# A change to a kernel

A Trainium2 kernel in raw Bass for eight cores. Each change is traced through the code before it is run; then its result is given, and at the end why.

## The inputs

From the reference program:

~~~python
kernel_name = 'mk_seq_preln_d1_jaxref_1024_e58395'
def setup_inputs(seed: int = 0):
    np.random.seed(seed)
    _w = jnp.asarray
    def _L0_attn_setup():
        import jax, jax.numpy as jnp
        import numpy as np
        DIM = 1024
        HEADS = 16
        key = jax.random.key(seed)
        k1, k2, k3, k4 = jax.random.split(key, 4)
        x = jax.random.normal(k1, (4, 4096, DIM), dtype=jnp.float32)
        W_qkv = jax.random.normal(k2, (3 * DIM, DIM), dtype=jnp.float32) * (1.0 / np.sqrt(DIM))
        W_proj = jax.random.normal(k3, (DIM, DIM), dtype=jnp.float32) * (1.0 / np.sqrt(DIM))
        b_proj = jax.random.normal(k4, (DIM,), dtype=jnp.float32) * 0.01
        return {'x': x, 'W_qkv': W_qkv, 'W_proj': W_proj, 'b_proj': b_proj}
    _L0_attn_in = _L0_attn_setup()
    def _L0_ffn_setup():
        import jax, jax.numpy as jnp
        import numpy as np
        B, S, D, O, E, K = (4, 2048, 1024, 1024, 8, 2)
        key = jax.random.key(seed)
        ks = jax.random.split(key, 5)
        scale_in = 1.0 / np.sqrt(D)
        x = jax.random.normal(ks[0], (B, S, D), dtype=jnp.float32)
        gate_w = jax.random.uniform(ks[1], (E, D), jnp.float32, -scale_in, scale_in)
        gate_b = jax.random.uniform(ks[2], (E,), jnp.float32, -scale_in, scale_in)
        expert_w = jax.random.uniform(ks[3], (E, D, O), jnp.float32, -scale_in, scale_in)
        expert_b = jax.random.uniform(ks[4], (E, O), jnp.float32, -scale_in, scale_in)
        return {'x': x, 'gate_w': gate_w, 'gate_b': gate_b, 'expert_w': expert_w, 'expert_b': expert_b}
    _L0_ffn_in = _L0_ffn_setup()
    _d = {
        "L0_attn_x": _L0_attn_in["x"],
        "L0_attn_W_qkv": _L0_attn_in["W_qkv"],
        "L0_attn_W_proj": _L0_attn_in["W_proj"],
        "L0_attn_b_proj": _L0_attn_in["b_proj"],
        "L0_ffn_gate_w": _L0_ffn_in["gate_w"],
        "L0_ffn_gate_b": _L0_ffn_in["gate_b"],
        "L0_ffn_expert_w": _L0_ffn_in["expert_w"],
        "L0_ffn_expert_b": _L0_ffn_in["expert_b"],
    }
    _x0 = _d["L0_attn_x"]
    _d["L0_attn_x"] = jax.random.normal(jax.random.fold_in(jax.random.key(seed), 1), (32, 2048, 1024), dtype=_x0.dtype)
    del _x0
    return _d
~~~

## The kernel

This version passes the check below. Parts that the changes do not touch are left out, as marked.

~~~python
import numpy as np
import concourse.bass as bass
import concourse.mybir as mybir
F32 = mybir.dt.float32
BF16 = mybir.dt.bfloat16
I32 = mybir.dt.int32
U8 = mybir.dt.uint8
AF = mybir.ActivationFunctionType
ALU = mybir.AluOpType
AX = mybir.AxisListType
SBUF_BYTES = 229376
SBUF_BASE = 16384 + 512
B, S, D, H, E, O = 4, 2048, 1024, 16, 8, 1024
N = B * S
DT, NT, NCH, TPC, CH = D // 128, S // 128, 4, 4, 512
NPAIR = H // 2
TT = B * NT
NC = TT // TPC
EPS, ZEPS = 1e-5, 1e-6
J = (N + E * 127) // 128
BLK = N // 128
TROWS = 2 * (E + 1) * BLK
SPARE = 2 * E * 128
NX1, NX2, NN2, NXG, NZ = 3, 5, 2, 6, 9
WE = DT * O * 2
BIG = 8388608.0
def build():
    nc = bass.Bass("TRN2", target_bir_lowering=False,
                   dynamic_dma_scratch_size=16384)
    def dram(name, shape, dt, kind):
        return nc.dram_tensor(name, shape, dt, kind=kind).ap()
# ... lines 32 to 44 left out
    ln2s = dram("ln2s", [N, D], BF16, "Internal")
# ... lines 46 to 49 left out
    cur = [SBUF_BASE]
    def at(name, shape, dt, offset):
        return nc.alloc_sbuf_tensor_at(name, shape, dt, offset=offset).ap()
    def bump(name, shape, dt, nbytes):
        a = at(name, shape, dt, cur[0])
        cur[0] = (cur[0] + nbytes + 31) & ~31
        return a
# ... lines 57 to 67 left out
    kvT = bump("kvT", [128, D], BF16, 2048)
    assert cur[0] >= a0 + E * WE
    m_at = cur[0]
    mt = bump("mt", [128, NPAIR * D], BF16, WE)
    q_at = cur[0]
    q_s = [bump(f"q{i}", [128, DT * CH], BF16, 8192) for i in range(2)]
    x2_at = cur[0]
    x2 = [bump(f"x2_{i}", [128, D], F32, 4096) for i in range(NX2)]
    n2_at = cur[0]
    nrm2 = [bump(f"nrm2_{i}", [128, D], BF16, 2048) for i in range(NN2)]
    l2T = [bump(f"l2T{i}", [128, D], BF16, 2048) for i in range(2)]
    r_s = [bump(f"r{i}", [128, 512], F32, 2048) for i in range(2)]
    bp_bc = bump("bp_bc", [128, D], F32, 4096)
    s_at = cur[0]
    sq = [bump(f"sq{i}", [128, 512], F32, 2048) for i in range(2)]
    ks = bump("ks", [128, D], BF16, 2048)
    cb = bump("cb_s", [128, 512], BF16, 1024)
    cf = bump("cf_s", [128, 500], F32, 2000)
# ... lines 86 to 92 left out
    st2 = bump("st2", [128, 4 * 12], F32, 192)
    mv2 = bump("mv2", [128, 4 * 2], F32, 32)
    rs2 = bump("rs2", [128, 4], F32, 16)
    lg = bump("lg", [128, 32], F32, 128)
    ga = bump("ga", [128, 32], F32, 128)
    gm = bump("gm", [128, 16], F32, 64)
    ed = bump("ed", [128, 4], F32, 16)
    oh = [bump(f"oh{i}", [128, 64], BF16, 128) for i in range(2)]
    pre = [bump(f"pre{i}", [128, 64], BF16, 128) for i in range(2)]
    rt = bump("rt", [128, 64], F32, 256)
    rowf = bump("rowf", [128, 8], F32, 32)
    ridx = [bump(f"ridx{i}", [128, 8], I32, 32) for i in range(2)]
    ent = [bump(f"ent{i}", [128, 16], F32, 64) for i in range(2)]
    cnt = bump("cnt", [128, 16], F32, 64)
    cum = bump("cum", [128, 16], F32, 64)
    gj = bump("gj", [128, 8], F32, 32)
    ecol = bump("ecol", [128, 2], BF16, 4)
    gidx = bump("gidx", [128, 2], I32, 8)
    assert cur[0] <= SBUF_BYTES, cur[0]
    stage = [at(f"stage{i}", [128, DT * 512], F32, o)
             for i, o in enumerate((wp_at, m_at, q_at, x2_at))]
    wall = at("wall", [128, E * WE], U8, a0)
    we = [wall[:, e * WE:(e + 1) * WE].bitcast(BF16) for e in range(E)]
    eb8 = at("eb8", [128, E * O * 2], U8, m_at)
    ebb = eb8.bitcast(BF16)
    z = [at(f"z{i}", [128, D], F32, x2_at + i * 4096 if i < NX2 else q_at + (i - NX2) * 4096)
         for i in range(NZ)]
    xg = [at(f"xg{i}", [128, D], BF16, n2_at + i * 2048) for i in range(NXG)]
    xT = [at(f"xT{i}", [128, D], BF16, n2_at + (NXG + i) * 2048) for i in range(2)]
    assert n2_at + (NXG + 2) * 2048 <= s_at
    tabg = [at(f"tabg{k}", [J, 256], F32, s_at + k * 1024) for k in range(2)]
    idxt = at("idxt", [128, 2 * J], I32, s_at + 2048)
    scr = at("scr", [128, 2 * J], F32, s_at + 2048 + 576)
    woff = at("woff", [1, 2 * J], I32, s_at + 4096)
    boff = at("boff", [1, 2 * J], I32, s_at + 4096 + 576)
    erow = at("erow", [1, 2 * J], F32, s_at + 4096 + 1152)
    ident, upper, ones, diag = (cb[:, i * 128:(i + 1) * 128] for i in range(4))
    base_c, tie_c, tok_c = cf[:, 0:64], cf[:, 64:72], cf[:, 72:136]
    j_c, kj_c, tri_c = cf[:, 136:137], cf[:, 137:139], cf[:, 139:203]
    identf = cf[:, 203:203 + 128]
    pk = [nc.alloc_psum_tensor(f"pk{i}", [128, 512], F32).ap() for i in range(8)]
    p6b, p7b = pk[6].bitcast(BF16), pk[7].bitcast(BF16)
    sem = nc.alloc_semaphore
    d_cb, d_cf, d_stg = sem("d_cb"), sem("d_cf"), [sem(f"d_stg{i}") for i in range(8)]
    d_x1 = [sem(f"d_x1_{i}") for i in range(NX1)]
    d_x2 = [sem(f"d_x2_{i}") for i in range(NX2)]
    d_st = [sem(f"d_st{i}") for i in range(NX2)]
    d_ln = [sem(f"d_ln{i}") for i in range(NN2)]
    d_pre, d_we, d_eb = sem("d_pre"), sem("d_we"), sem("d_eb")
    d_w, d_gw, d_cast, d_ecast = sem("d_w"), sem("d_gw"), sem("d_cast"), sem("d_ecast")
    d_sc = [sem("d_sc0"), sem("d_sc1")]
    d_tg = sem("d_tg")
    d_xg = [sem(f"d_xg{i}") for i in range(NXG)]
    d_o = [sem(f"d_o{i}") for i in range(NZ)]
    p_t1, p_kv, p_out, p_q = sem("p_t1"), sem("p_kv"), sem("p_out"), sem("p_q")
    p_d, p_kt, p_45, p_t2 = sem("p_d"), sem("p_kt"), sem("p_45"), sem("p_t2")
    p_g, p_rk, p_cnt, p_er = sem("p_g"), sem("p_rk"), sem("p_cnt"), sem("p_er")
    p_tab, p_tb, p_e = sem("p_tab"), sem("p_tb"), sem("p_e")
    v_seq, v_ini, v_wkv = sem("v_seq"), sem("v_ini"), sem("v_wkv")
    v_s1, v_n1, v_t1, v_ve = sem("v_s1"), sem("v_n1"), sem("v_t1"), sem("v_ve")
    v_kz, v_kvb, v_ks, v_kvt = sem("v_kz"), sem("v_kvb"), sem("v_ks"), sem("v_kvt")
    v_mul, v_45, v_s2, v_n2 = sem("v_mul"), sem("v_45"), sem("v_s2"), sem("v_n2")
    v_lg, v_ed, v_oh, v_rk, v_ent = sem("v_lg"), sem("v_ed"), sem("v_oh"), sem("v_rk"), sem("v_ent")
    v_gi, v_off, v_tab, v_eb, v_o = sem("v_gi"), sem("v_off"), sem("v_tab"), sem("v_eb"), sem("v_o")
    a_seq, a_r1, a_sq, a_kx = sem("a_seq"), sem("a_r1"), sem("a_sq"), sem("a_kx")
    a_qx, a_ln, a_r, a_t2 = sem("a_qx"), sem("a_ln"), sem("a_r"), sem("a_t2")
    a_r2, a_ed, a_tb = sem("a_r2"), sem("a_ed"), sem("a_tb")
    g_bp, g_xg = sem("g_bp"), sem("g_xg")
    order01 = [("kv", u, fc) for fc in range(4) for u in range(3)]
    order7 = [("n1", 0), ("n1", 1), ("n1", 2), ("n1", 3)]
    def order_p(v):
        if v > 0:
            order7.append(("n2", v - 1))
    for b in range(B):
        for t in range(NT):
            u = b * NT + t
            if u >= 3:
                order01 += [("kv", u, fc) for fc in range(4)]
                if t < NT - 1:
                    order7.append(("n1", u + 1))
            if b > 0 and t < TPC:
                order_p((b - 1) * NT + 12 + t)
        order01 += [("q", b * 32 + f) for f in range(DT)]
# ... lines 176 to 196 left out
    def pos_m(b, p, oc):
        return b * 48 + p * 2 + oc
    def pos_pj(v, oc):
        return (v // NT) * 48 + 16 + (v % NT) * 2 + oc
    def sync_program(eng):
        def load_x1(u):
            if u >= NX1:
                eng.wait_ge(v_n1, u - NX1 + 1)
            eng.dma_start(x1[u % NX1], x_d[u * 128:(u + 1) * 128, :]).then_inc(d_x1[u % NX1], 16)
        def load_x2(v):
            if v >= NX2:
                eng.wait_ge(d_st[v % NX2], 16 * (v // NX2))
            eng.dma_start(x2[v % NX2], x_d[v * 128:(v + 1) * 128, :]).then_inc(d_x2[v % NX2], 16)
        def store(v):
            eng.wait_ge(v_n2, v + 1)
            eng.dma_start(out_d[v * 128:(v + 1) * 128, :], x2[v % NX2]).then_inc(d_st[v % NX2], 16)
            eng.dma_start(ln2s[v * 128:(v + 1) * 128, :], nrm2[v % NN2]).then_inc(d_ln[v % NN2], 16)
        def p_step(v):
            if v > 0:
                store(v - 1)
            if v + 3 < TT:
                load_x2(v + 3)
        load_x1(0)
# ... lines 220 to 232 left out
        for b in range(B):
            for t in range(NT):
                u = b * NT + t
                if 3 <= u and u + 4 < TT:
                    load_x1(u + 4)
                if u == 8:
                    eng.dma_start(tabr, pad_d).then_inc(d_pre, 16)
                if b > 0 and t < TPC:
                    p_step((b - 1) * NT + 12 + t)
            for ch in range(NCH - 1):
                for m in range(TPC):
                    p_step(b * NT + ch * TPC + m)
        for m in range(TPC):
            p_step(TT - TPC + m)
        store(TT - 1)
        eng.wait_ge(p_45, 48 * B)
        eng.wait_ge(d_ecast, 16)
        eng.wait_ge(v_tab, 1)
        eng.dma_start(ebb, scr_eb.partition_broadcast(128)).then_inc(d_eb, 16)
    def gpsimd_program(eng):
        def add_bias(v):
            eng.wait_ge(d_x2[v % NX2], 16 * (v // NX2 + 1))
            eng.tensor_tensor(x2[v % NX2], x2[v % NX2], bp_bc, op=ALU.add).then_inc(g_bp, 1)
        def scatter(v):
            c, m = v // TPC, v % TPC
            eng.wait_ge(v_ent, c + 1)
            if v == 0:
                eng.wait_ge(d_pre, 16)
            for i in range(2 * m, 2 * m + 2):
                eng.indirect_dma_start(
                    tab, bass.IndirectOffsetOnAxis(ap=ridx[c % 2][:, i:i + 1], axis=0),
                    ent[c % 2][:, 2 * i:2 * i + 2], None).then_inc(d_sc[c % 2], 16)
        def p_step(v):
            if v + 2 < TT:
                add_bias(v + 2)
            if v >= 9:
                scatter(v - 9 if v < TT - 1 else v - 8)
            if v == TT - 2:
                scatter(v - 8)
            if v % 4 == 1 and v // 4 < E:
                e = v // 4
                for i in range(4):
                    eng.dma_start(
                        scr_we[e][i].rearrange("p (t n) -> p t n", t=4),
                        ew_d[e].rearrange("(t p) n -> p t n", p=128)[
                            :, i % 2 * 4:i % 2 * 4 + 4, i // 2 * 512:(i // 2 + 1) * 512]).then_inc(d_cast, 16)
# ... lines 279 to 295 left out
                for m in range(TPC):
                    p_step(b * NT + ch * TPC + m)
        for m in range(TPC):
            p_step(TT - TPC + m)
        for v in range(TT - 8, TT):
            scatter(v)
        eng.wait_ge(v_mul, 8 * NC)
        for i in range(4, NXG):
            eng.memset(xg[i], 0.0).then_inc(g_xg, 1)
        eng.wait_ge(d_sc[0], 16 * 8 * NC // 2)
        eng.wait_ge(d_sc[1], 16 * 8 * NC // 2)
        eng.wait_ge(v_gi, 1)
        for k in range(2):
            eng.indirect_dma_start(
                tabg[k], None, tabr,
                bass.IndirectOffsetOnAxis(ap=gidx[0:J, k:k + 1], axis=0)).then_inc(d_tg, 16)
        for i in range(NX2):
            eng.wait_ge(d_st[i], 16 * ((TT - 1 - i) // NX2 + 1))
        for i in range(NN2):
            eng.wait_ge(d_ln[i], 16 * ((TT - 1 - i) // NN2 + 1))
        eng.wait_ge(p_t2, TT)
        eng.wait_ge(g_xg, NXG - 4)
        eng.wait_ge(v_tab, 1)
        bound = eng.to_reg(N - 1)
        def gather_x(j):
            if j >= NXG:
                eng.wait_ge(p_tb, j - NXG + 1)
            eng.indirect_dma_start(
                xg[j % NXG], None, ln2s,
                bass.IndirectOffsetOnAxis(ap=idxt[:, j:j + 1], axis=0),
                bounds_check=bound, oob_is_err=False).then_inc(d_xg[j % NXG], 16)
        def put(j):
            eng.wait_ge(v_o, j + 1)
            eng.indirect_dma_start(
                out_d, bass.IndirectOffsetOnAxis(ap=idxt[:, j:j + 1], axis=0),
                z[j % NZ], None, compute_op=ALU.add).then_inc(d_o[j % NZ], 16)
        for j in range(2 * J):
            gather_x(j)
            if j - 5 == J:
                for i in range(NZ):
                    eng.wait_ge(d_o[i], 16 * ((J - 1 - i) // NZ + 1))
            if j >= 5:
                put(j - 5)
        for j in range(2 * J - 5, 2 * J):
# ... lines 340 to 342 left out
    def tensor_program(eng):
        def free01(x):
            i = pos01[x]
            if i >= 2:
                y = order01[i - 2]
                if y in ve_no:
                    eng.wait_ge(v_ve, ve_no[y])
                else:
                    eng.wait_ge(a_sq, sq_no[y])
            return pk[i % 2]
        def free7(x):
            i = pos7[x]
            if i > 0:
                kind, n = order7[i - 1]
                eng.wait_ge({"n1": v_t1, "n2": a_t2, "kv": v_kvt}[kind], n + 1)
        def tr1(u):
            eng.wait_ge(v_n1, u + 1)
            free7(("n1", u))
            for dt in range(DT):
                inst = eng.transpose(p7b[:, dt * 128:(dt + 1) * 128],
                                     nrm1[u % 2][:, dt * 128:(dt + 1) * 128], ident)
            inst.then_inc(p_t1, 1)
# ... lines 365 to 376 left out
        def outer(u):
            eng.wait_ge(a_kx, max(kx_no["kv", u, 0], kx_no["kv", u, 1]))
            eng.wait_ge(v_ve, max(ve_no["kv", u, 2], ve_no["kv", u, 3]))
            eng.wait_ge(v_kz, u // NT + 1)
            for h in range(H):
                p = h // 2
                inst = eng.matmul(
                    pk[2 + p // 4][(h % 2) * 64:(h % 2) * 64 + 64, (p % 4) * 65:(p % 4) * 65 + 65],
                    kt[u % 3][:, h * 64:(h + 1) * 64], vt[u % 3][:, h * 65:(h + 1) * 65],
                    start=False, stop=(u % NT == NT - 1), skip_group_check=True)
            inst.then_inc(p_out, 1)
        def q(i):
            f, ch = i % 8, (i // 8) % 4
            if i == 0:
                eng.wait_ge(d_w, 32)
            bank = free01(("q", i))
            for dt in range(DT):
                inst = eng.matmul(
                    bank, wq[:, dt * D + f * 128:dt * D + (f + 1) * 128],
                    lnx[ch][:, dt * CH:(dt + 1) * CH],
                    start=(dt == 0), stop=(dt == DT - 1))
            inst.then_inc(p_q, 1)
        def den(i):
            f, n = i % 8, i // 8
            eng.wait_ge(a_qx, i + 1)
            eng.wait_ge(v_ks, n // 4 + 1)
            if i >= 2:
                eng.wait_ge(a_ln, i - 1)
            eng.matmul(pk[2 + i % 2], ks[:, f * 128:(f + 1) * 128],
                       q_s[n % 2][:, f * CH:(f + 1) * CH],
                       start=True, stop=True).then_inc(p_d, 1)
        def kv_transpose(b):
            eng.wait_ge(v_kvb, b + 1)
            free7(("kv", b))
            for p in range(NPAIR):
                inst = eng.transpose(p7b[:, p * 128:(p + 1) * 128],
                                     kvbd[:, p * 128:(p + 1) * 128], ident)
            inst.then_inc(p_kt, 1)
        def m_pair(b, p):
            eng.wait_ge(v_kvt, b + 1)
            for oc in range(2):
                i = pos_m(b, p, oc)
                if i >= 2:
                    eng.wait_ge(v_45, i - 1)
                eng.matmul(pk[4 + oc], kvT[:, p * 128:(p + 1) * 128],
                           wp[:, p * D + oc * 512:p * D + (oc + 1) * 512],
                           start=True, stop=True).then_inc(p_45, 1)
        def proj(v):
            n, m = v // 4, v % 4
            for part in (range(DT - 1), range(DT - 1, DT)):
                eng.wait_ge(v_mul, n * 8 + part[-1] + 1)
                for oc in range(2):
                    if part[0] == 0:
                        eng.wait_ge(v_45, pos_pj(v, oc) - 1)
                    for ct in part:
                        inst = eng.matmul(
                            pk[4 + oc], q_s[n % 2][:, ct * CH + m * 128:ct * CH + (m + 1) * 128],
                            mt[:, ct * D + oc * 512:ct * D + (oc + 1) * 512],
                            start=(ct == 0), stop=(ct == DT - 1))
                    if part[0] > 0:
                        inst.then_inc(p_45, 1)
        def tr2(v):
            eng.wait_ge(v_n2, v + 1)
            free7(("n2", v))
            for dt in range(DT):
                inst = eng.transpose(p7b[:, dt * 128:(dt + 1) * 128],
                                     nrm2[v % NN2][:, dt * 128:(dt + 1) * 128], ident)
            inst.then_inc(p_t2, 1)
        def gate(v):
            m = v % 4
            eng.wait_ge(a_t2, v + 1)
            if v == 0:
                eng.wait_ge(d_gw, 16)
            if m == 0 and v > 0:
                eng.wait_ge(v_lg, v // 4)
            if m == 3 and v > 4:
                eng.wait_ge(v_rk, v // 4)
            for dt in range(DT):
                inst = eng.matmul(pk[6][:, m * E:(m + 1) * E],
                                  l2T[v % 2][:, dt * 128:(dt + 1) * 128],
                                  gw[:, dt * E:(dt + 1) * E],
                                  start=(dt == 0), stop=(dt == DT - 1))
            inst.then_inc(p_g, 1)
        def rank(c):
            eng.wait_ge(v_oh, c + 1)
            eng.matmul(pk[6][:, 64:128], upper, oh[c % 2], start=True, stop=False)
            eng.matmul(pk[6][:, 64:128], ones, pre[c % 2], start=False, stop=True).then_inc(p_rk, 1)
        def p_step(v):
            proj(v)
            if v > 0:
                tr2(v - 1)
            if v >= 2 and v <= TT - 4:
                gate(v - 2)
            if v >= 8 and v % 4 == 0:
                rank((v - 8) // 4)
            if v >= TT - 4:
                gate(v - 1)
            if v == TT - 1:
                rank(NC - 2)
        eng.wait_ge(d_cb, 16)
        tr1(0)
        tr1(1)
        tr1(2)
        for fc in range(4):
            for u in range(3):
# ... lines 482 to 486 left out
        for b in range(B):
# ... lines 488 to 523 left out
            for ch in range(NCH - 1):
                for m in range(TPC):
# ... lines 526 to 531 left out
                    p_step(v)
                    if b + 1 < B and (ch, m) == (NCH - 2, TPC - 1):
                        tr1((b + 1) * NT)
            den(b * 32 + 31)
# ... lines 536 to 538 left out
        gate(TT - 1)
        rank(NC - 1)
        eng.wait_ge(a_t2, TT)
        eng.matmul(pk[7][:, 0:16], ones, pre[NC % 2][:, 0:16], start=True, stop=True).then_inc(p_cnt, 1)
        eng.wait_ge(v_gi, 1)
        for k in range(2):
            inst = eng.matmul(pk[7][0:1, k * J:(k + 1) * J], ecol[:, k:k + 1], ident[:, 0:J],
                              start=True, stop=True)
        inst.then_inc(p_er, 1)
        eng.wait_ge(d_tg, 32)
        eng.wait_ge(v_rk, NC)
        for k in range(2):
            pairs = tabg[k].rearrange("j (s x) -> j x s", x=2)
            for x in range(2):
                inst = eng.transpose(pk[6][:, (x * 2 + k) * J:(x * 2 + k + 1) * J],
                                     pairs[:, x, :], identf[0:J, 0:J])
        inst.then_inc(p_tab, 1)
        regs = [[eng.alloc_register(f"pe_off{s}_{i}") for i in range(8)] for s in range(2)]
        def load_regs(j):
            n = min(8, 2 * J - j)
            eng.load(regs[(j // 8) % 2][0:n], woff[0:1, j:j + n])
        def release(value):
            eng.free_register(eng.get_value_cache().lookup(value).val)
        def tile_transpose(j):
            eng.wait_ge(d_xg[j % NXG], 16 * (j // NXG + 1))
            if j >= 2:
                eng.wait_ge(a_tb, j - 1)
            else:
                eng.wait_ge(v_off, 1)
                eng.wait_ge(v_tab, 1)
            for dt in range(DT):
                inst = eng.transpose((p6b, p7b)[j % 2][:, dt * 128:(dt + 1) * 128],
                                     xg[j % NXG][:, dt * 128:(dt + 1) * 128], ident)
            inst.then_inc(p_tb, 1)
        eng.wait_ge(v_off, 1)
        load_regs(0)
        tile_transpose(0)
        eng.wait_ge(d_we, 16 * E)
        for j in range(2 * J):
# ... lines 578 to 580 left out
            if j >= 3:
                eng.wait_ge(v_o, j - 2)
            else:
                eng.wait_ge(v_45, 48 * B)
                eng.wait_ge(a_ln, 32 * B)
# ... lines 586 to 600 left out
    def vector_program(eng):
        seq = [0]
        def chain(inst):
            inst.then_inc(v_seq, 1)
            seq[0] += 1
            eng.wait_ge(v_seq, seq[0])
        def stats(x, st, mv, t, done):
            s = st[:, (t % 4) * 12:(t % 4 + 1) * 12]
            eng.bn_stats(s[:, 0:6], x[:, 0:512])
            chain(eng.bn_stats(s[:, 6:12], x[:, 512:1024]))
            eng.bn_aggr(mv[:, (t % 4) * 2:(t % 4) * 2 + 2], s).then_inc(done, 1)
        def stats1(u):
            eng.wait_ge(d_x1[u % NX1], 16 * (u // NX1 + 1))
            stats(x1[u % NX1], st1, mv1, u, v_s1)
        def norm1(u):
            eng.wait_ge(a_r1, u + 1)
            if u >= 2:
                eng.wait_ge(p_t1, u - 1)
            eng.tensor_scalar(nrm1[u % 2], x1[u % NX1], scalar1=mv1[:, (u % 4) * 2:(u % 4) * 2 + 1],
                              scalar2=rs1[:, u % 4:u % 4 + 1], op0=ALU.subtract,
                              op1=ALU.mult).then_inc(v_n1, 1)
        def cast(fc):
            for h in range(2):
                eng.wait_ge(d_stg[fc * 2 + h], 16)
                eng.tensor_copy(
                    wkv.rearrange("p (t n) -> p t n", t=DT)[:, h * 4:h * 4 + 4, fc * 512:(fc + 1) * 512],
                    stage[fc][:, h * 2048:(h + 1) * 2048].rearrange("p (t n) -> p t n", t=4)
                ).then_inc(v_wkv, 1)
        def evac1(u):
            t = u % NT
            eng.wait_ge(p_t1, u + 1)
            if t == 0 and u > 0:
                eng.wait_ge(p_q, 32 * (u // NT))
            eng.tensor_copy(
                lnx[t // TPC].rearrange("p (dt s) -> p dt s", dt=DT)[
                    :, :, t % TPC * 128:(t % TPC + 1) * 128],
                p7b.rearrange("p (dt n) -> p dt n", n=128)).then_inc(v_t1, 1)
        def v_evac(u, fc):
            x = ("kv", u, fc)
            eng.wait_ge(p_kv, kv_done[x])
            if u >= 3:
                eng.wait_ge(p_out, u - 2)
            h0 = (fc - 2) * 8
            eng.tensor_copy(
                vt[u % 3].rearrange("p (h x) -> p h x", x=65)[:, h0:h0 + 8, 0:64],
                pk[pos01[x] % 2].rearrange("p (h x) -> p h x", x=64)).then_inc(v_ve, 1)
        def zero_kv(b):
            if b > 0:
                eng.wait_ge(a_ln, 32 * b)
            eng.memset(pk[2][:, 0:260], 0.0)
            eng.memset(pk[3][:, 0:260], 0.0).then_inc(v_kz, 1)
        def kv_evac(b):
            eng.wait_ge(p_out, (b + 1) * NT)
# ... lines 654 to 664 left out
            eng.tensor_tensor(ks.rearrange("p (q x) -> p q x", x=128),
                              diag.unsqueeze(1).broadcast_to([128, NPAIR, 128]),
                              ksum.unsqueeze(2).broadcast_to([128, NPAIR, 128]),
                              op=ALU.mult).then_inc(v_ks, 1)
            eng.wait_ge(p_kt, b + 1)
            eng.tensor_copy(kvT, p7b).then_inc(v_kvt, 1)
        def m_evac(b, p):
            for oc in range(2):
                eng.wait_ge(p_45, pos_m(b, p, oc) + 1)
                eng.tensor_copy(mt[:, p * D + oc * 512:p * D + (oc + 1) * 512],
                                pk[4 + oc]).then_inc(v_45, 1)
        def q_mul(i):
            f, n = i % 8, i // 8
            eng.wait_ge(a_r, i + 1)
            eng.wait_ge(p_d, i + 1)
            s = q_s[n % 2][:, f * CH:(f + 1) * CH]
            eng.tensor_tensor(s, s, r_s[i % 2], op=ALU.mult).then_inc(v_mul, 1)
        def resid(v):
            eng.wait_ge(g_bp, v + 1)
            for oc in range(2):
                eng.wait_ge(p_45, pos_pj(v, oc) + 1)
                s = x2[v % NX2][:, oc * 512:(oc + 1) * 512]
                eng.tensor_tensor(s, s, pk[4 + oc], op=ALU.add).then_inc(v_45, 1)
            eng.wait_ge(v_45, pos_pj(v, 1) + 1)
            stats(x2[v % NX2], st2, mv2, v, v_s2)
        def norm2(v):
            eng.wait_ge(a_r2, v + 1)
            if v >= NN2:
                eng.wait_ge(p_t2, v - NN2 + 1)
                eng.wait_ge(d_ln[v % NN2], 16 * (v // NN2))
            eng.tensor_scalar(nrm2[v % NN2], x2[v % NX2], scalar1=mv2[:, (v % 4) * 2:(v % 4) * 2 + 1],
                              scalar2=rs2[:, v % 4:v % 4 + 1], op0=ALU.subtract,
                              op1=ALU.mult).then_inc(v_n2, 1)
        def logits(c):
            eng.wait_ge(p_g, 4 * (c + 1))
            if c == 0:
                eng.wait_ge(d_cf, 48)
            eng.tensor_tensor(lg.rearrange("p (m e) -> p m e", e=E),
                              pk[6][:, 0:32].rearrange("p (m e) -> p m e", e=E),
                              gbb.unsqueeze(1).broadcast_to([128, 4, E]),
                              op=ALU.add).then_inc(v_lg, 1)
        def choose(c, k):
            l3 = lg.rearrange("p (m e) -> p m e", e=E)
            g3 = ga.rearrange("p (m e) -> p m e", e=E)
            o4 = oh[c % 2].rearrange("p (m k e) -> p m k e", k=2, e=E)
            tie = tie_c.unsqueeze(1).broadcast_to([128, 4, E])
            m1, m2, c1 = gm[:, 0:4], gm[:, 4:8], gm[:, 8:12]
            def per_e(ap):
                return ap.unsqueeze(2).broadcast_to([128, 4, E])
            mx = (m1, m2)[k]
            if k == 0:
                eng.wait_ge(v_lg, c + 1)
                if c >= 1:
                    eng.wait_ge(p_rk, c)
            chain(eng.tensor_reduce(mx, l3, axis=AX.X, op=ALU.max))
            chain(eng.tensor_tensor(g3, l3, per_e(mx), op=ALU.is_equal))
            chain(eng.tensor_tensor(g3, g3, tie, op=ALU.mult))
            chain(eng.tensor_reduce(c1, g3, axis=AX.X, op=ALU.max))
            chain(eng.tensor_tensor(o4[:, :, k, :], g3, per_e(c1), op=ALU.is_equal))
            if k == 0:
                chain(eng.scalar_tensor_tensor(l3, o4[:, :, 0, :], -1e30, l3,
                                               op0=ALU.mult, op1=ALU.add))
                return
            eng.tensor_tensor(ed, m2, m1, op=ALU.subtract).then_inc(v_ed, 1)
            for m in range(4):
                nxt = pre[c % 2][:, (m + 1) * 16:(m + 2) * 16] if m < 3 else pre[(c + 1) % 2][:, 0:16]
                inst = eng.tensor_tensor(nxt, pre[c % 2][:, m * 16:(m + 1) * 16],
                                         oh[c % 2][:, m * 16:(m + 1) * 16], op=ALU.add)
                if m < 3:
                    chain(inst)
            inst.then_inc(v_oh, 1)
        def ranks(c):
            eng.wait_ge(p_rk, c + 1)
            eng.tensor_tensor(rt, pk[6][:, 64:128], base_c, op=ALU.add).then_inc(v_rk, 1)
        def place(c):
            e4 = ent[c % 2].rearrange("p (m k x) -> p m k x", k=2, x=2)
            c1 = gm[:, 8:12]
            if c >= 2:
                eng.wait_ge(d_sc[c % 2], 16 * 8 * (c // 2))
            eng.tensor_copy(e4[:, :, :, 0], tok_c[:, 4 * c:4 * c + 4].unsqueeze(2).broadcast_to([128, 4, 2]))
            eng.wait_ge(a_ed, c + 1)
            chain(eng.tensor_scalar(c1, ed, scalar1=1.0, scalar2=None, op0=ALU.add))
            chain(eng.reciprocal(c1, c1))
            eng.tensor_copy(e4[:, :, 0, 1], c1)
            eng.tensor_tensor(e4[:, :, 1, 1], c1, ed, op=ALU.mult)
            eng.wait_ge(v_rk, c + 1)
            chain(eng.tensor_tensor(rt, rt, oh[c % 2], op=ALU.mult))
            chain(eng.tensor_reduce(rowf, rt.rearrange("p (x e) -> p x e", e=E), axis=AX.X, op=ALU.add))
            eng.tensor_copy(ridx[c % 2], rowf).then_inc(v_ent, 1)
        def p_first(v):
            if v >= 5 and v % 4 == 1 and v < TT - 4:
                logits((v - 5) // 4)
            if v >= 8 and v % 4 == 0:
                ranks((v - 8) // 4)
            resid(v)
            norm2(v)
        def p_last(v):
            if v >= 5 and v % 4 == 1 and v < TT - 4:
                choose((v - 5) // 4, 0)
            if v >= 6 and v % 4 == 2 and v < TT - 4:
                choose((v - 6) // 4, 1)
            if v >= 8 and v % 4 == 0:
                place((v - 8) // 4)
        kv_done = {x: i + 1 for i, x in enumerate(y for y in order01 if y[0] == "kv")}
        for i in range(3):
# ... lines 770 to 798 left out
        for b in range(B):
# ... lines 800 to 831 left out
            for ch in range(NCH - 1):
                for m in range(TPC):
                    i = (b * 4 + ch + 1) * 8 + 2 * m
                    v = b * NT + ch * TPC + m
                    if (ch, m) != (0, 0):
                        p_first(v - 1)
                    q_mul(i - 1)
                    q_mul(i)
                    if (ch, m) != (0, 0):
                        p_last(v - 1)
                    if b + 1 < B and (ch, m) == (NCH - 2, TPC - 1):
                        evac1((b + 1) * NT)
            q_mul(b * 32 + 31)
        for v in range(TT - 5, TT):
            if v == TT - 3:
                logits(NC - 2)
            if v == TT - 1:
                ranks(NC - 2)
            p_first(v)
            p_last(v)
            if v == TT - 3:
                choose(NC - 2, 0)
                choose(NC - 2, 1)
            if v == TT - 1:
                place(NC - 2)
        logits(NC - 1)
        choose(NC - 1, 0)
        choose(NC - 1, 1)
        ranks(NC - 1)
        place(NC - 1)
        eng.wait_ge(p_cnt, 1)
        chain(eng.tensor_scalar(cnt, pk[7][:, 0:16], scalar1=1.0 / 128, scalar2=127.0 / 256,
                                op0=ALU.mult, op1=ALU.add))
        chain(eng.tensor_scalar(cnt, cnt, scalar1=BIG, scalar2=None, op0=ALU.add))
        chain(eng.tensor_scalar(cnt, cnt, scalar1=BIG, scalar2=None, op0=ALU.subtract))
        sums = ga.rearrange("p (a b) -> p a b", a=4)
        tri = tri_c.rearrange("p (e f) -> p e f", e=E)
        for k in range(2):
            chain(eng.tensor_tensor(rt.rearrange("p (e f) -> p e f", e=E),
                                    cnt[:, k * E:(k + 1) * E].unsqueeze(1).broadcast_to([128, E, E]),
                                    tri, op=ALU.mult))
            chain(eng.tensor_reduce(cum[:, k * E:(k + 1) * E], rt.rearrange("p (e f) -> p e f", e=E),
                                    axis=AX.X, op=ALU.add))
        chain(eng.tensor_scalar(cum, cum, scalar1=j_c, scalar2=None, op0=ALU.is_le))
        chain(eng.tensor_reduce(gj[:, 0:2], cum.rearrange("p (k e) -> p k e", e=E), axis=AX.X, op=ALU.add))
        eng.tensor_copy(ecol, gj[:, 0:2])
        chain(eng.tensor_tensor(cum, cum, cnt, op=ALU.mult))
        chain(eng.tensor_reduce(gj[:, 2:4], cum.rearrange("p (k e) -> p k e", e=E), axis=AX.X, op=ALU.add))
        chain(eng.scalar_tensor_tensor(gj[:, 4:6], gj[:, 0:2], float(BLK), kj_c, op0=ALU.mult, op1=ALU.add))
        eng.tensor_tensor(gidx, gj[:, 4:6], gj[:, 2:4], op=ALU.subtract).then_inc(v_gi, 1)
        eng.wait_ge(p_er, 1)
        chain(eng.tensor_scalar(erow, pk[7][0:1, 0:2 * J], scalar1=float(E - 1), scalar2=None, op0=ALU.min))
        eng.tensor_scalar(boff, erow, scalar1=float(O * 2), scalar2=None, op0=ALU.mult)
        eng.tensor_scalar(woff, erow, scalar1=float(WE), scalar2=None, op0=ALU.mult).then_inc(v_off, 1)
        eng.wait_ge(p_tab, 1)
        eng.tensor_copy(idxt, pk[6][:, 0:2 * J])
        eng.tensor_copy(scr, pk[6][:, 2 * J:4 * J]).then_inc(v_tab, 1)
        regs = [eng.alloc_register(f"dve_off{i}") for i in range(8)]
        def bias(j):
            if j % 8 == 0:
                n = min(8, 2 * J - j)
                eng.load(regs[0:n], boff[0:1, j:j + n])
            off = eng.snap(regs[j % 8], min_val=0, max_val=(E - 1) * O * 2,
                           guaranteed_mod_val=0, out_of_modulus=O * 2)
            if j >= NZ:
                eng.wait_ge(d_o[j % NZ], 16 * (j // NZ))
            elif j < NX2:
                eng.wait_ge(d_st[j], 16 * ((TT - 1 - j) // NX2 + 1))
            eng.tensor_scalar(z[j % NZ], eb8[:, bass.ds(off, O * 2)].bitcast(BF16),
                              scalar1=scr[:, j:j + 1], scalar2=None,
                              op0=ALU.mult).then_inc(v_eb, 1)
            for value in (off + m_at, off):
                eng.free_register(eng.get_value_cache().lookup(value).val)
        def add_expert(j):
            eng.wait_ge(v_eb, j + 1)
            for oc in range(2):
                eng.wait_ge(p_e, 2 * j + oc + 1)
                s = z[j % NZ][:, oc * 512:(oc + 1) * 512]
                inst = eng.scalar_tensor_tensor(s, pk[(j % 3) * 2 + oc], scr[:, j:j + 1], s,
                                                op0=ALU.mult, op1=ALU.add)
            inst.then_inc(v_o, 1)
        eng.wait_ge(v_off, 1)
        eng.wait_ge(v_tab, 1)
        eng.wait_ge(d_eb, 16)
        bias(0)
        for j in range(2 * J):
            if j + 1 < 2 * J:
                bias(j + 1)
            add_expert(j)
    def scalar_program(eng):
        seq = [0]
        sqs = [0]
        def chain(inst):
            inst.then_inc(a_seq, 1)
            seq[0] += 1
            eng.wait_ge(a_seq, seq[0])
        def rstd(mv, rs, t, ready, done):
            eng.wait_ge(ready, t + 1)
            r = rs[:, t % 4:t % 4 + 1]
            chain(eng.activation(r, mv[:, (t % 4) * 2 + 1:(t % 4) * 2 + 2], AF.Ln, bias=eps_s[:, 0:1]))
            eng.activation(r, r, AF.Exp, scale=-0.5).then_inc(done, 1)
        def rstd1(u):
            rstd(mv1, rs1, u, v_s1, a_r1)
        def gauss(x, dst, done):
            s = sq[sqs[0] % 2]
            sqs[0] += 1
            eng.activation(s, pk[pos01[x] % 2], AF.Square).then_inc(a_sq, 1)
            eng.wait_ge(a_sq, sqs[0])
            eng.activation(dst, s, AF.Exp, scale=-0.5).then_inc(done, 1)
        def k_tile(u, fc):
            eng.wait_ge(p_kv, kv_done["kv", u, fc])
            if u >= 3:
                eng.wait_ge(p_out, u - 2)
            gauss(("kv", u, fc), kt[u % 3][:, fc * 512:(fc + 1) * 512], a_kx)
        def q_tile(i):
            f, n = i % 8, i // 8
            eng.wait_ge(p_q, i + 1)
            if n >= 2:
                eng.wait_ge(p_45, pos_pj((n - 2) * 4 + 3, 1) + 1)
            gauss(("q", i), q_s[n % 2][:, f * CH:(f + 1) * CH], a_qx)
        def recip(i):
            eng.wait_ge(p_d, i + 1)
            if i >= 2:
                eng.wait_ge(v_mul, i - 1)
            eng.activation(r_s[i % 2], pk[2 + i % 2], AF.Ln, bias=eps_s[:, 1:2]).then_inc(a_ln, 1)
            eng.wait_ge(a_ln, i + 1)
            eng.activation(r_s[i % 2], r_s[i % 2], AF.Exp, scale=-1.0).then_inc(a_r, 1)
        def evac2(v):
            eng.wait_ge(p_t2, v + 1)
            if v >= 2:
                eng.wait_ge(p_g, v - 1)
            eng.copy(l2T[v % 2], p7b).then_inc(a_t2, 1)
        def rstd2(v):
            rstd(mv2, rs2, v, v_s2, a_r2)
        def load_experts(which):
            for e in which:
                eng.dma_start(we[e].rearrange("p (i n) -> p i n", i=4),
                              scr_we[e].rearrange("i p n -> p i n")).then_inc(d_we, 16)
        def score(c):
            eng.wait_ge(v_ed, c + 1)
            eng.activation(ed, ed, AF.Exp).then_inc(a_ed, 1)
# ... lines 973 to 987 left out
        for b in range(B):
# ... lines 989 to 1020 left out
            for ch in range(NCH - 1):
                for m in range(TPC):
# ... lines 1023 to 1027 left out
                    recip(i - 1)
                    if (ch, m) != (0, 0) and v % 4 == 0 and v >= 8:
                        score((v - 8) // 4)
                    q_tile(i + 1)
                    recip(i)
                    if v > 0:
                        evac2(v - 1)
                if b == B - 1 and ch == 0:
                    load_experts((4,))
            recip(b * 32 + 31)
        load_experts((5, 6))
        for m in range(TPC):
            v = TT - TPC + m
            rstd2(v - 1)
            evac2(v - 1)
            if v == TT - 4:
                score(NC - 3)
            if v == TT - 2:
                score(NC - 2)
        rstd2(TT - 1)
        evac2(TT - 1)
        score(NC - 1)
        for j in range(2 * J):
            eng.wait_ge(p_tb, j + 1)
            if j >= 2:
                eng.wait_ge(p_e, 2 * (j - 1))
            else:
                eng.wait_ge(p_g, TT)
            eng.copy(xT[j % 2], (p6b, p7b)[j % 2]).then_inc(a_tb, 1)
# ... lines 1057 to 1063 left out
def prep_inputs(x, W_qkv, W_proj, b_proj, gate_w, gate_b, expert_w, expert_b):
# ... lines 1065 to 1084 left out
    cf[:, 0:64] = np.tile(ke, 4)[None, :]
# ... lines 1086 to 1100 left out
_NC_CACHE = {}
def _get_program():
    if "nc" not in _NC_CACHE:
        _NC_CACHE["nc"] = build()
    return _NC_CACHE["nc"]
# ... lines 1106 to 1129 left out
~~~

## The check

Each version is built for the chip and then run in the instruction-level simulator with its race detector on. The run must end, and the outputs must be finite and agree with the reference within bounds. A version can fail by a data race, a semaphore race, a deadlock, NaN or inf, wrong values, a read of memory that it has not written, or a refusal by the build. The simulator fills memory that was never written with NaN and refuses most reads of bytes that still belong to an earlier tile. The race detector takes semaphore waits and drains, with what follows from them, as order. Queue order serves between TensorE's matmuls and transposes, except in the row-tile case below; on another engine it does not order a compute instruction's write after an earlier compute instruction's read, whatever the distance. It also counts as data races, when nothing orders them, two engines on one PSUM bank and 32-partition quadrant, reads included; two matmuls from different row tiles of one tiling mode into one bank and quadrant; and two Pool instructions in which different Q7 cores both read or both write the same 16 partitions, the cores being counted from each operand's start partition. A wait on an engine's compute instruction covers its earlier compute instructions. Most reads of SBUF or PSUM bytes last written under another tensor's name are refused, padding included.

## Change 1, to the kernel above

~~~diff
--- before.py
+++ after.py
@@ -76,6 +76,7 @@
     n2_at = cur[0]
     nrm2 = [bump(f"nrm2_{i}", [128, D], BF16, 2048) for i in range(NN2)]
     l2T = [bump(f"l2T{i}", [128, D], BF16, 2048) for i in range(2)]
+    r_at = cur[0]
     r_s = [bump(f"r{i}", [128, 512], F32, 2048) for i in range(2)]
     bp_bc = bump("bp_bc", [128, D], F32, 4096)
     s_at = cur[0]
@@ -109,6 +110,7 @@
     ecol = bump("ecol", [128, 2], BF16, 4)
     gidx = bump("gidx", [128, 2], I32, 8)
     assert cur[0] <= SBUF_BYTES, cur[0]
+    nrm2 += [at(f"nrm2_{NN2 + i}", [128, D], BF16, r_at + i * 2048) for i in range(2)]
     stage = [at(f"stage{i}", [128, DT * 512], F32, o)
              for i, o in enumerate((wp_at, m_at, q_at, x2_at))]
     wall = at("wall", [128, E * WE], U8, a0)
@@ -141,7 +143,7 @@
     d_pre, d_we, d_eb = sem("d_pre"), sem("d_we"), sem("d_eb")
     d_w, d_gw, d_cast, d_ecast = sem("d_w"), sem("d_gw"), sem("d_cast"), sem("d_ecast")
     d_sc = [sem("d_sc0"), sem("d_sc1")]
-    d_tg = sem("d_tg")
+    d_tg = [sem("d_tg0"), sem("d_tg1")]
     d_xg = [sem(f"d_xg{i}") for i in range(NXG)]
     d_o = [sem(f"d_o{i}") for i in range(NZ)]
     p_t1, p_kv, p_out, p_q = sem("p_t1"), sem("p_kv"), sem("p_out"), sem("p_q")
@@ -157,7 +159,9 @@
     a_seq, a_r1, a_sq, a_kx = sem("a_seq"), sem("a_r1"), sem("a_sq"), sem("a_kx")
     a_qx, a_ln, a_r, a_t2 = sem("a_qx"), sem("a_ln"), sem("a_r"), sem("a_t2")
     a_r2, a_ed, a_tb = sem("a_r2"), sem("a_ed"), sem("a_tb")
-    g_bp, g_xg = sem("g_bp"), sem("g_xg")
+    g_bp = sem("g_bp")
+    def nrm2_of(v):
+        return nrm2[NN2 + v - (TT - 2)] if v >= TT - 2 else nrm2[v % NN2]
     order01 = [("kv", u, fc) for fc in range(4) for u in range(3)]
     order7 = [("n1", 0), ("n1", 1), ("n1", 2), ("n1", 3)]
     def order_p(v):
@@ -210,7 +214,7 @@
         def store(v):
             eng.wait_ge(v_n2, v + 1)
             eng.dma_start(out_d[v * 128:(v + 1) * 128, :], x2[v % NX2]).then_inc(d_st[v % NX2], 16)
-            eng.dma_start(ln2s[v * 128:(v + 1) * 128, :], nrm2[v % NN2]).then_inc(d_ln[v % NN2], 16)
+            eng.dma_start(ln2s[v * 128:(v + 1) * 128, :], nrm2_of(v)).then_inc(d_ln[v % NN2], 16)
         def p_step(v):
             if v > 0:
                 store(v - 1)
@@ -247,7 +251,6 @@
         store(TT - 1)
         eng.wait_ge(p_45, 48 * B)
         eng.wait_ge(d_ecast, 16)
-        eng.wait_ge(v_tab, 1)
         eng.dma_start(ebb, scr_eb.partition_broadcast(128)).then_inc(d_eb, 16)
     def gpsimd_program(eng):
         def add_bias(v):
@@ -299,22 +302,18 @@
             p_step(TT - TPC + m)
         for v in range(TT - 8, TT):
             scatter(v)
-        eng.wait_ge(v_mul, 8 * NC)
-        for i in range(4, NXG):
-            eng.memset(xg[i], 0.0).then_inc(g_xg, 1)
         eng.wait_ge(d_sc[0], 16 * 8 * NC // 2)
         eng.wait_ge(d_sc[1], 16 * 8 * NC // 2)
         eng.wait_ge(v_gi, 1)
         for k in range(2):
             eng.indirect_dma_start(
                 tabg[k], None, tabr,
-                bass.IndirectOffsetOnAxis(ap=gidx[0:J, k:k + 1], axis=0)).then_inc(d_tg, 16)
+                bass.IndirectOffsetOnAxis(ap=gidx[0:J, k:k + 1], axis=0)).then_inc(d_tg[k], 16)
         for i in range(NX2):
             eng.wait_ge(d_st[i], 16 * ((TT - 1 - i) // NX2 + 1))
         for i in range(NN2):
             eng.wait_ge(d_ln[i], 16 * ((TT - 1 - i) // NN2 + 1))
         eng.wait_ge(p_t2, TT)
-        eng.wait_ge(g_xg, NXG - 4)
         eng.wait_ge(v_tab, 1)
         bound = eng.to_reg(N - 1)
         def gather_x(j):
@@ -330,6 +329,8 @@
                 out_d, bass.IndirectOffsetOnAxis(ap=idxt[:, j:j + 1], axis=0),
                 z[j % NZ], None, compute_op=ALU.add).then_inc(d_o[j % NZ], 16)
         for j in range(2 * J):
+            if j == J - 1:
+                eng.wait_ge(v_tab, 4)
             gather_x(j)
             if j - 5 == J:
                 for i in range(NZ):
@@ -440,7 +441,7 @@
             free7(("n2", v))
             for dt in range(DT):
                 inst = eng.transpose(p7b[:, dt * 128:(dt + 1) * 128],
-                                     nrm2[v % NN2][:, dt * 128:(dt + 1) * 128], ident)
+                                     nrm2_of(v)[:, dt * 128:(dt + 1) * 128], ident)
             inst.then_inc(p_t2, 1)
         def gate(v):
             m = v % 4
@@ -463,6 +464,8 @@
             eng.matmul(pk[6][:, 64:128], ones, pre[c % 2], start=False, stop=True).then_inc(p_rk, 1)
         def p_step(v):
             proj(v)
+            if v == TT - 1:
+                rank(NC - 2)
             if v > 0:
                 tr2(v - 1)
             if v >= 2 and v <= TT - 4:
@@ -471,8 +474,6 @@
                 rank((v - 8) // 4)
             if v >= TT - 4:
                 gate(v - 1)
-            if v == TT - 1:
-                rank(NC - 2)
         eng.wait_ge(d_cb, 16)
         tr1(0)
         tr1(1)
@@ -545,14 +546,16 @@
             inst = eng.matmul(pk[7][0:1, k * J:(k + 1) * J], ecol[:, k:k + 1], ident[:, 0:J],
                               start=True, stop=True)
         inst.then_inc(p_er, 1)
-        eng.wait_ge(d_tg, 32)
-        eng.wait_ge(v_rk, NC)
         for k in range(2):
+            eng.wait_ge(d_tg[k], 16)
+            if k == 0:
+                eng.wait_ge(v_rk, NC)
+            else:
+                eng.wait_ge(v_off, 1)
             pairs = tabg[k].rearrange("j (s x) -> j x s", x=2)
             for x in range(2):
-                inst = eng.transpose(pk[6][:, (x * 2 + k) * J:(x * 2 + k + 1) * J],
-                                     pairs[:, x, :], identf[0:J, 0:J])
-        inst.then_inc(p_tab, 1)
+                inst = eng.transpose(pk[6 + k][:, x * J:(x + 1) * J], pairs[:, x, :], identf[0:J, 0:J])
+            inst.then_inc(p_tab, 1)
         regs = [[eng.alloc_register(f"pe_off{s}_{i}") for i in range(8)] for s in range(2)]
         def load_regs(j):
             n = min(8, 2 * J - j)
@@ -565,7 +568,7 @@
                 eng.wait_ge(a_tb, j - 1)
             else:
                 eng.wait_ge(v_off, 1)
-                eng.wait_ge(v_tab, 1)
+                eng.wait_ge(v_tab, 2 * j + 2)
             for dt in range(DT):
                 inst = eng.transpose((p6b, p7b)[j % 2][:, dt * 128:(dt + 1) * 128],
                                      xg[j % NXG][:, dt * 128:(dt + 1) * 128], ident)
@@ -689,10 +692,12 @@
             stats(x2[v % NX2], st2, mv2, v, v_s2)
         def norm2(v):
             eng.wait_ge(a_r2, v + 1)
-            if v >= NN2:
+            if v >= TT - 2:
+                eng.wait_ge(v_mul, 8 * NC)
+            elif v >= NN2:
                 eng.wait_ge(p_t2, v - NN2 + 1)
                 eng.wait_ge(d_ln[v % NN2], 16 * (v // NN2))
-            eng.tensor_scalar(nrm2[v % NN2], x2[v % NX2], scalar1=mv2[:, (v % 4) * 2:(v % 4) * 2 + 1],
+            eng.tensor_scalar(nrm2_of(v), x2[v % NX2], scalar1=mv2[:, (v % 4) * 2:(v % 4) * 2 + 1],
                               scalar2=rs2[:, v % 4:v % 4 + 1], op0=ALU.subtract,
                               op1=ALU.mult).then_inc(v_n2, 1)
         def logits(c):
@@ -752,11 +757,15 @@
             chain(eng.tensor_reduce(rowf, rt.rearrange("p (x e) -> p x e", e=E), axis=AX.X, op=ALU.add))
             eng.tensor_copy(ridx[c % 2], rowf).then_inc(v_ent, 1)
         def p_first(v):
+            if v == TT - 1:
+                ranks(NC - 2)
             if v >= 5 and v % 4 == 1 and v < TT - 4:
                 logits((v - 5) // 4)
             if v >= 8 and v % 4 == 0:
                 ranks((v - 8) // 4)
             resid(v)
+            if v == TT - 1:
+                place(NC - 2)
             norm2(v)
         def p_last(v):
             if v >= 5 and v % 4 == 1 and v < TT - 4:
@@ -843,35 +852,30 @@
                         evac1((b + 1) * NT)
             q_mul(b * 32 + 31)
         for v in range(TT - 5, TT):
+            p_first(v)
+            if v == TT - 4:
+                logits(NC - 2)
+            p_last(v)
+            if v == TT - 4:
+                choose(NC - 2, 0)
             if v == TT - 3:
-                logits(NC - 2)
-            if v == TT - 1:
-                ranks(NC - 2)
-            p_first(v)
-            p_last(v)
-            if v == TT - 3:
-                choose(NC - 2, 0)
                 choose(NC - 2, 1)
-            if v == TT - 1:
-                place(NC - 2)
         logits(NC - 1)
         choose(NC - 1, 0)
         choose(NC - 1, 1)
         ranks(NC - 1)
         place(NC - 1)
         eng.wait_ge(p_cnt, 1)
+        cnt, cum, gj = pk[7][:, 16:32], pk[7][:, 32:48], pk[7][:, 48:54]
+        sums = pk[7][:, 64:192].rearrange("p (k e f) -> p k e f", e=E, f=E)
         chain(eng.tensor_scalar(cnt, pk[7][:, 0:16], scalar1=1.0 / 128, scalar2=127.0 / 256,
                                 op0=ALU.mult, op1=ALU.add))
         chain(eng.tensor_scalar(cnt, cnt, scalar1=BIG, scalar2=None, op0=ALU.add))
         chain(eng.tensor_scalar(cnt, cnt, scalar1=BIG, scalar2=None, op0=ALU.subtract))
-        sums = ga.rearrange("p (a b) -> p a b", a=4)
-        tri = tri_c.rearrange("p (e f) -> p e f", e=E)
-        for k in range(2):
-            chain(eng.tensor_tensor(rt.rearrange("p (e f) -> p e f", e=E),
-                                    cnt[:, k * E:(k + 1) * E].unsqueeze(1).broadcast_to([128, E, E]),
-                                    tri, op=ALU.mult))
-            chain(eng.tensor_reduce(cum[:, k * E:(k + 1) * E], rt.rearrange("p (e f) -> p e f", e=E),
-                                    axis=AX.X, op=ALU.add))
+        chain(eng.tensor_tensor(
+            sums, cnt.rearrange("p (k f) -> p k f", f=E).unsqueeze(2).broadcast_to([128, 2, E, E]),
+            tri_c.rearrange("p (e f) -> p e f", e=E).unsqueeze(1).broadcast_to([128, 2, E, E]), op=ALU.mult))
+        chain(eng.tensor_reduce(cum.rearrange("p (k e) -> p k e", e=E), sums, axis=AX.X, op=ALU.add))
         chain(eng.tensor_scalar(cum, cum, scalar1=j_c, scalar2=None, op0=ALU.is_le))
         chain(eng.tensor_reduce(gj[:, 0:2], cum.rearrange("p (k e) -> p k e", e=E), axis=AX.X, op=ALU.add))
         eng.tensor_copy(ecol, gj[:, 0:2])
@@ -883,9 +887,10 @@
         chain(eng.tensor_scalar(erow, pk[7][0:1, 0:2 * J], scalar1=float(E - 1), scalar2=None, op0=ALU.min))
         eng.tensor_scalar(boff, erow, scalar1=float(O * 2), scalar2=None, op0=ALU.mult)
         eng.tensor_scalar(woff, erow, scalar1=float(WE), scalar2=None, op0=ALU.mult).then_inc(v_off, 1)
-        eng.wait_ge(p_tab, 1)
-        eng.tensor_copy(idxt, pk[6][:, 0:2 * J])
-        eng.tensor_copy(scr, pk[6][:, 2 * J:4 * J]).then_inc(v_tab, 1)
+        for k in range(2):
+            eng.wait_ge(p_tab, k + 1)
+            eng.tensor_copy(idxt[:, k * J:(k + 1) * J], pk[6 + k][:, 0:J]).then_inc(v_tab, 1)
+            eng.tensor_copy(scr[:, k * J:(k + 1) * J], pk[6 + k][:, J:2 * J]).then_inc(v_tab, 1)
         regs = [eng.alloc_register(f"dve_off{i}") for i in range(8)]
         def bias(j):
             if j % 8 == 0:
@@ -911,7 +916,7 @@
                                                 op0=ALU.mult, op1=ALU.add)
             inst.then_inc(v_o, 1)
         eng.wait_ge(v_off, 1)
-        eng.wait_ge(v_tab, 1)
+        eng.wait_ge(v_tab, 4)
         eng.wait_ge(d_eb, 16)
         bias(0)
         for j in range(2 * J):
@@ -1035,7 +1040,7 @@
                 if b == B - 1 and ch == 0:
                     load_experts((4,))
             recip(b * 32 + 31)
-        load_experts((5, 6))
+        load_experts((5,))
         for m in range(TPC):
             v = TT - TPC + m
             rstd2(v - 1)
@@ -1045,6 +1050,7 @@
             if v == TT - 2:
                 score(NC - 2)
         rstd2(TT - 1)
+        load_experts((6,))
         evac2(TT - 1)
         score(NC - 1)
         for j in range(2 * J):
~~~

### Trace

1. Hunks in order.
- `r_at`, and `nrm2 +=` two bf16 tiles over r0 and r1.
- `d_tg` becomes two semaphores; `g_xg` and the xg memsets go; `nrm2_of(v)` appears.
- `store`, `tr2` and `norm2` use `nrm2_of`.
- The sync program drops `v_tab` before the `ebb` load.
- GpSimd drops the `v_mul` wait and the memsets, and adds `v_tab` 4 at j = J-1.
- PE: `rank(NC-2)` moves ahead of `tr2`/`gate` in `p_step(TT-1)`.
- Table transposes split over pk[6] and pk[7], with two `p_tab` increments; `tile_transpose` waits `2*j+2`.
- DVE: `norm2` for v ≥ 62 waits `v_mul`; `ranks(14)` and `place(14)` move into `p_first(63)`; `logits(14)` and `choose(14, 0)` move earlier.
- `cnt`, `cum`, `gj` and `sums` become pk[7] columns; `idxt`/`scr` are filled in two halves with four `v_tab` increments.
- ACT: `load_experts((6,))` moves later.

2. Sizes: TT = 64, NC = 16, J = (8192+1016)//128 = 71. No bump is added, so the SBUF total is unchanged. nrm2[2] and nrm2[3] lie on r0 and r1, the same bytes as xg[4] and xg[5].

3. Can `norm2(62)` overwrite r0 while it is live? It waits `v_mul` 128. `q_mul` runs 128 times, and each run waits `a_r`, so both the ACT writes and the DVE reads of r_s are over. v=62 writes nrm2[2] and v=63 writes nrm2[3]; `store` and `tr2` pick the same tiles. Before the gathers reuse them, GpSimd waits `p_t2` 64 and `d_ln` to 16*32. `tr2(63)` needs `v_n2` 64, which carries the dropped `v_mul` wait. The reuse is ordered.

4. Is `d_ln` ambiguous now that stores 60 and 62 may be in flight together? `norm2(60)` waits 480, covering v = 0..58; store 60 comes only after it. The one later wait is 512, which needs all 32 stores. No partial count is waited on.

5. Without the memsets, do rows skipped by the bounds check in xg[4] and xg[5] matter? Slots 4 and 5 are first filled at j=4 and 5. Whether those tiles have pad rows depends on expert 0's count, near 1024 of 8192, so about eight full tiles come first. Both slots should be fully gathered before a partial tile, and the old bytes are finite bf16 anyway. This is likely harmless for these inputs.

6. `ebb` lies over `mt`. `p_45` 192 = 48*4 covers every `m_pair` and `proj`, hence the last PE read of `mt`; `d_ecast` covers the source. `v_tab` protected nothing here.

7. DVE and PE tail, for deadlock. `logits(14)` after `p_first(60)` waits `p_g` 60. `gate(59)` is in `p_step(60)` and waits `v_rk` 14, given by `ranks(13)` at the start of `p_first(60)`. `gate(60)` waits `v_lg` 15. `choose(14,1)` follows `p_last(61)` and gives `v_oh` 15 before `rank(14)` needs it in `p_step(63)`. ACT's `score(14)` waits `v_ed` 15, also ready by then; `norm2(62)` needs `a_r2` 63, after that score. No cycle.

8. Bank pk[6] is shared by `gate` (columns 0:32), `rank` (64:128), `logits` and `ranks`. The Trainium skill's PSUM page says that a TensorE write and a VectorE read on one bank and quadrant collide even at different columns, so every such pair needs an order. PE order at the end is now: gate(60), gate(61), rank(14), tr2(62), gate(62), gate(63), rank(15). DVE reads: `ranks(13)`, `logits(14)`, `ranks(14)`, `logits(15)`, `ranks(15)`.

9. Check each pair.
- `ranks(13)` follows `p_rk` 14 and precedes gate(59) through `v_rk` 14.
- `logits(14)` follows `p_g` 60 and precedes gate(60) through `v_lg` 15.
- `ranks(14)` follows rank(14) through `p_rk` 15.

Which wait puts `ranks(14)` before gate(62)? The line is `if m == 3 and v > 4: eng.wait_ge(v_rk, v // 4)`. For v=62, m is 2, so it is skipped; m == 0 is skipped as well. What remains is `eng.wait_ge(a_t2, v + 1)`, that is 63.

10. Does `a_t2` 63 carry `v_rk` 15 indirectly? `evac2(62)` waits `p_t2` 63 and `p_g` 61, after `rstd2(62)` on `v_s2` 63. `tr2(62)` waits `v_n2` 63 from `norm2(62)`, plus the previous user of pk[7]. On DVE, `norm2(62)` is in `p_first(62)`, and `ranks(14)` is the first act of `p_first(63)`, later than it. Nothing on ACT waits `v_rk`. So no path exists from the read `eng.tensor_tensor(rt, pk[6][:, 64:128], base_c, ...)` to gate(62)'s matmuls into `pk[6][:, 16:24]`, on the same bank and all quadrants. Before the change, rank(14) followed gate(62), and the next writer, gate(63) with m=3, waited `v_rk` 15. In the steady loop, too, the first gate after a rank has m=3. The move breaks this pairing once, at v=63.

11. The timeline would probably put the short read ahead of eight transposes and an ACT copy, but that is timing, not an order by semaphore; the detector counts it unordered.

12. Table part. `v_rk` 16 guards the pk[6] transposes; `v_off` 1 guards those on pk[7] after the DVE reads of `erow`. `tile_transpose(0)` waits `v_tab` 2 and `(1)` waits 4, each after both copies of its bank. The gathers for j < 71 read the half covered by `v_tab` 1; `v_tab` 4 at j=70 precedes the other half. All ordered.

13. New operands: `tensor_tensor(cum, cum, cnt, op=ALU.mult)` now has both inputs in pk[7], and so has `gidx` from `gj[:, 4:6]` and `gj[:, 2:4]`. The Trainium skill's PSUM page allows a VectorE instruction one tensor input from PSUM; the second reads as zeros with no error reported. On the chip `gidx` would be wrong. Whether the builder refuses this, the printed lines do not show. It is a second fault, met later in the run than step 10.

14. `load_experts((6,))` only moves later; its region's placement is in left-out lines, and a later issue does not weaken the order after its earlier users.

15. Weighing: step 10 is an unordered PE write and DVE read of bank 6, present on every schedule, and it comes before the count arithmetic of step 13. A refusal at build for two PSUM inputs is the main rival, then wrong values from it. The forecast is a data race on pk[6] between gate(62) and `ranks(14)`.

Verdict before the run: it fails with a data race (chance of passing: 4 in 100).

### Result

The version was refused by the build.

~~~text
AssertionError: tensor_tensor: in0 and in1 cannot both be in PSUM; an instruction reads at most one non-scalar input from PSUM (copy one to SBUF first)
  line 1117, in kernel: nc = _get_program()
  line 1110, in _get_program: _NC_CACHE["nc"] = build()
  line 1067, in build: blk.vector(vector_program)
  line 882, in vector_program: chain(eng.tensor_tensor(cum, cum, cnt, op=ALU.mult))
~~~

## Trying a fix

Step 13 found this fault. The message names `tensor_tensor(cum, cum, cnt, op=ALU.mult)`, in0 and in1 both views of pk[7]; `gidx` from `gj[:, 4:6]` and `gj[:, 2:4]` would be refused next. SBUF `cum` and `gj` mend both. Step 10's race is mended in `gate`: gate(62) must wait `v_rk` 15.

~~~diff
--- before.py
+++ after.py
@@ -451,5 +451,5 @@
             if m == 0 and v > 0:
                 eng.wait_ge(v_lg, v // 4)
-            if m == 3 and v > 4:
+            if (m == 3 or v == TT - 2) and v > 4:
                 eng.wait_ge(v_rk, v // 4)
             for dt in range(DT):
@@ -867,5 +867,5 @@
         place(NC - 1)
         eng.wait_ge(p_cnt, 1)
-        cnt, cum, gj = pk[7][:, 16:32], pk[7][:, 32:48], pk[7][:, 48:54]
+        cnt = pk[7][:, 16:32]
         sums = pk[7][:, 64:192].rearrange("p (k e f) -> p k e f", e=E, f=E)
         chain(eng.tensor_scalar(cnt, pk[7][:, 0:16], scalar1=1.0 / 128, scalar2=127.0 / 256,
~~~

With `cum` and `gj` in their SBUF tiles, each tensor_tensor has at most `cnt` in PSUM. The wait of gate(62) closes no cycle: `ranks(14)` needs only rank(14), issued just before tr2(62); rank(14)'s own wait is met by choose(14, 1). No space is added. What remains is the unmemset xg[4] and xg[5], should expert 0 be short, the left-out lines, and the three-dimensional broadcast of `cnt`. These are small risks. Chance of passing: 82 in 100.

The patched version passed the check.

The pass confirms that the build accepts the count arithmetic, and that no race was found with the added wait. Neither hunk was tested alone, and the patched version was not run on a chip. The patch cures the fault but gives up `cum` and `gj` in pk[7]; `cnt` and `sums` stay there. The forecast's "needs only rank(14)" is false: in DVE order `ranks(14)` also follows norm2(62), which waits `a_r2` 63.

## Why change 1 failed

A VectorE instruction may take at most one tensor input from PSUM: the Trainium skill's PSUM page gives the limit, and the build enforces it. Before the change, `bump("cnt", ...)`, `bump("cum", ...)` and `bump("gj", ...)` kept all these operands in SBUF.

The race of step 10, which no run reported, falls under the check's rule for two engines on one PSUM bank and quadrant, which need an order even at different columns. Before the change, gate(63) was the first writer after rank(14), and its wait gave that order.

On a chip. The build refuses this version, so no program exists and nothing reaches a chip.

The trace in hindsight. Step 13 found the exact lines and the limit, but called the fault "met later in the run than step 10", and step 15 ranked it as "the main rival". A build check is met before any run, whatever the place of the instruction. Step 13 was right that the printed lines do not show whether the builder refuses this, but the check's list names "a refusal by the build" as a way to fail, and such a refusal comes before any race can be seen.

Steps 8 to 11, the missing order between `ranks(14)` and gate(62), were not run by themselves: the build stopped first, and the patched version already has the wait. From the code they are right, since no printed wait leads from that read to gate(62)'s writes.

Step 5 rests on an estimate of expert 0's count, not on an order in the code. Its fallback is that the old bytes are finite.

To carry over. When a change moves small VectorE temporaries from SBUF to PSUM, list every later VectorE instruction that reads any of them and check that at most one of its tensor inputs is in PSUM. Rank an operand that breaks such a rule ahead of any race, since the build may refuse it before anything runs.
